# A change to a kernel

A Trainium2 kernel in raw Bass. Each change is traced through the code before it is run; then its result is given, and at the end why.

## The inputs

From the reference program:

~~~python
kernel_name = 'mk_conv_preact_d4_conv_nchw16_r2_52a106'
~~~

The reference program's inputs, by name, type and shape:

~~~text
x: float32 [8, 16, 64, 64]
L0_conv_W: float32 [4, 4, 48, 48, 3, 3]
L0_conv_b: float32 [4, 4, 48]
L1_conv_weight: float32 [16, 16, 3, 3]
L2_conv_base_weight: float32 [16, 16, 9, 9]
L2_conv_spline_weight: float32 [16, 16, 9, 9, 8]
L2_conv_spline_scaler: float32 [16, 16, 9, 9]
L2_conv_bias_weight: float32 [16]
L3_conv_combinator: float32 [16, 144]
L3_conv_bias: float32 [16]
~~~

## The kernel

This version passes the check below. Parts that the changes do not touch are left out, as marked.

~~~python
from contextlib import ExitStack
import numpy as np
import concourse.bass as bass
from concourse import mybir
P = 128
C = 16
YI = 8
YB = 8
WD = 64
HT = 64
PW = WD + 2
PIX = YB * WD
B = 8
X_SPLIT = 5
OUT_SPLIT = 5
RING = 4
HALO = 2 * C
K3 = 3
NG = 3
KC = K3 * C
TAPS = 9
TRIPLE = 3
MAIN_TILES = NG * K3 * NG
TILES = MAIN_TILES + K3 * NG
FSLOTS = 8
BASES = 8
NJ = 2
FEATS = BASES + 1
CB_COLUMNS = 48
HALO_FEATS = 3
EDGE_TILES = HALO_FEATS
RING2 = 6
CHUNK = YB * PW
SLAB = CHUNK + 2 * PW
PIECE = 4 * CHUNK
KSLOT = 8 * CHUNK
SLOTS_K = 2
SLOTS_F = 3
SLOTS_S = 3
SLOTS_O = 4
RIGHT, UP, DOWN = range(3)
GN_EPS = 1e-5
class Count:
    def __init__(self):
        self.base, self.n = 0, 0
    def next(self):
        self.n += 1
        return self.base + self.n
    def enter(self, base):
        self.base, self.n = base, 0
class Cell:
    def __init__(self, k, n_in, outs):
        self.k, self.n_in, self.outs = k, n_in, outs
        self.m = m = len(outs)
        self.ry = {3: 2, 2: 4, 1: 8}[m]
        self.nb = HT // self.ry
        self.rows = m * self.ry * C
# ... lines 58 to 60 left out
        self.chunks = self.nb // YB
        self.kind = f"{n_in}{m}"
        self.pieces = 2 if self.kind == "33" else 1
        self.in_rows = 6 * C if self.kind == "12" else P
        self.dup_at = {"33": 2 * CHUNK, "13": 0, "22": 2 * CHUNK, "21": 2 * CHUNK}.get(self.kind)
def lattice():
    cells = []
    for col in range(4):
        for row in range(4):
            k = col * 4 + row
            n_in = 1 if col == 0 else 2 if row in (0, 3) else 3
            outs = []
            if col < 3:
                outs.append((RIGHT, k + 4, 0))
            elif row == 3:
                outs.append((RIGHT, None, 0))
            if row > 0 and col < 3:
                outs.append((UP, k + 3, 1))
            if row < 3:
                outs.append((DOWN, k + 1, 0 if col == 0 else 1 if row == 2 else 2))
            cells.append(Cell(k, n_in, outs))
    return cells
TERMS = {"33": [(0, 0, 0), (0, 1, 1), (0, 2, 2), (2 * CHUNK, 0, 3), (2 * CHUNK, 2, 4)],
         "13": [(0, 0, 0), (0, 2, 1)],
         "12": [(0, 0, 0), (0, 1, 1), (0, 2, 2)],
         "22": [(0, 0, 0), (0, 1, 1), (0, 2, 2), (2 * CHUNK, 0, 3), (2 * CHUNK, 2, 4)],
         "21": [(g * CHUNK, dx, g * K3 + dx) for g in range(2) for dx in range(K3)]
               + [(2 * CHUNK, 0, 6), (2 * CHUNK, 2, 7)],
         "31": [(g * CHUNK, dx, g * K3 + dx) for g in range(3) for dx in range(K3)]
               + [(3 * CHUNK, dx, 9 + dx) for dx in range(K3)]}
TILES_OF = {"33": 5, "13": 2, "12": 3, "22": 5, "21": 8, "31": 12}
SPLIT = {"33": 4 * CHUNK, "13": 4 * CHUNK, "12": 2 * CHUNK, "22": 4 * CHUNK, "21": 3 * CHUNK, "31": 4 * CHUNK}
W_AT = {5: 0, 9: 0, 6: 960, 10: 960, 0: 1920, 3: 1920, 1: 2688, 2: 3072,
        4: 3456, 8: 3456, 7: 4736, 11: 4736, 13: 6016, 14: 0, 12: 9216, 15: 9216}
WA_SIZE = 9216 + 2 * 8 * P
Z_AT, Z_SIZE = 6016, 3072
def kernel_rows(cell):
    ry = cell.ry
    k16 = C
    for g in range(cell.n_in):
        if cell.kind == "33" and g < 2 or cell.kind == "12":
            for r in range(ry):
                yield g, r, g * 4 * k16 + r * k16, 3, 0, 0, 3, 0
        elif cell.kind in ("33", "13"):
            tile = 3 if cell.kind == "33" else 0
            for r in range(ry):
                yield g, r, r * k16, 3, 0, 0, 1, tile
                yield g, r, 4 * k16 + r * k16, 3, 0, 1, 1, tile
                yield g, r, r * k16, 3, 0, 2, 1, tile + 1
        else:
            base, tile = (g * 4 * k16, 0) if cell.kind == "22" else (0, g * K3)
            for r in range(ry):
                first, last = max(r - 1, 0), min(r + 1, ry - 1)
                yield g, r, base + first * k16, last - first + 1, first - r + 1, 0, 3, tile
            for side, r, ky in ((0, 0, 0), (1, ry - 1, 2)):
                row = g * 2 * k16 + side * k16
                if cell.kind == "31":
                    yield g, r, row, 1, ky, 0, 3, 9
                else:
                    tile_b = 3 if cell.kind == "22" else 6
                    yield g, r, row, 1, ky, 0, 1, tile_b
                    yield g, r, 4 * k16 + row, 1, ky, 1, 1, tile_b
                    yield g, r, row, 1, ky, 2, 1, tile_b + 1
def banded_rows():
    for r in range(YI):
        first, last = max(r - 1, 0), min(r + 1, YI - 1)
        yield r, first * C, last - first + 1, first - r + 1
def input_loads(cell):
    ry, nq = cell.ry, cell.nq
    def halos(g, top, bottom, col):
        if nq > 1:
            yield top, C, col + CHUNK, nq - 1, g, ry - 1, 0, 0
        yield top, C, col, 1, g, YI - 1, 0, -1
        if nq > 1:
            yield bottom, C, col, nq - 1, g, 0, 1, 0
        yield bottom, C, col + (nq - 1) * CHUNK, 1, g, 0, 0, 1
    if cell.kind in ("33", "13", "12"):
        for g in range(cell.n_in):
            row, col = (0, cell.run) if g == 2 else (g * 4 * C, 0)
            yield row + C, ry * C, col, nq, g, 0, 0, 0
            yield from halos(g, row, row + C + ry * C, col)
    else:
        own = 1 if cell.kind == "22" else cell.n_in
        for g in range(cell.n_in):
            if cell.kind == "22":
                yield g * 4 * C, ry * C, 0, nq, g, 0, 0, 0
            else:
# ... lines 148 to 150 left out
def build(nc, x, l0w, l0b, l1w, l2base, l2spline, l2scale, l2bias, l3w, l3bias, consts, out):
    F32, F32R = mybir.dt.float32, mybir.dt.float32r
    ALU, ACT = mybir.AluOpType, mybir.ActivationFunctionType
    cells = lattice()
    NC = len(cells)
    STEPS = NC * B
# ... lines 157 to 160 left out
    for cell in cells:
# ... lines 162 to 169 left out
    TOTP, TOTCH = pieces_before[-1], chunks_before[-1]
    dups_before = [0]
    for cell in cells:
        for b in range(B * cell.pieces):
            dups_before.append(dups_before[-1] + (cell.dup_at is not None))
    def piece_step(i):
        return max(s for s in range(STEPS) if pieces_before[s] <= i)
    def chunks_to(i):
        s = piece_step(i)
        return chunks_before[s] + cells[s // B].chunks * (i - pieces_before[s] + 1) // cells[s // B].pieces
    def piece_slot(i):
        return (i + 2) % SLOTS_F
    T_AT = [TOTP, TOTP + 2 * B, TOTP + 2 * B + EDGE_TILES + FEATS * B]
    O_AT = {1: TOTCH, 3: TOTCH + B}
    TURNS = ["cell0", "cell1"]
    TURN_STEPS = {}
# ... lines 186 to 191 left out
    TURN_AT = {name: n + 1 for n, name in enumerate(TURNS)}
    TP_DMAS = {"circular": 2, "conv": 2, "kan": 2}
    for cell in cells:
# ... lines 195 to 200 left out
    ORDER = [("rows", 0), ("rows", 1)]
    for b in range(B):
        ORDER += [("halo", b)] + ([("rows", b + 2)] if b + 2 < B else [])
    ORDER_AT = {tile: n + 1 for n, tile in enumerate(ORDER)}
    DIN = [nc.dram_tensor(f"lattice_in{cell.k}", (B, cell.n_in * P, SLAB), F32, kind="Internal").ap()
           for cell in cells]
    TP = {f"cell{cell.k}": nc.dram_tensor(f"taps_cell{cell.k}", (2, cell.n_in, KC, K3 * cell.m * C), F32,
                                          kind="Internal").ap() for cell in cells}
    for name, columns in (("circular", KC), ("conv", KC), ("kan", FEATS * KC)):
        TP[name] = nc.dram_tensor(f"taps_{name}", (2, 1, KC, columns), F32, kind="Internal").ap()
    ctx = ExitStack()
    with ctx:
        def sb(name, shape, dt=F32):
            return ctx.enter_context(nc.sbuf_tensor(name, shape, dt))
        def sem(name):
            return ctx.enter_context(nc.semaphore(name))
        X = sb("X", [P, B, PIX])
        S = sb("S", [P, 28 * CHUNK])
        F = sb("F", [P, SLOTS_F * 2 * PIECE], F32R)
        WA = sb("WA", [P, WA_SIZE], F32R)
        W1 = sb("W1", [P, 2, 4, P], F32R)
        W3 = sb("W3", [P, 2, 6, P], F32R)
        KS = sb("KS", [P, 1782])
        RAW = [sb(f"RAW{i}", [NG * C, NG * C * 9]) for i in range(2)]
        RAW_ONE = [sb(f"RAW_ONE{i}", [C, C * 9]) for i in range(2)]
        WT = sb("WT", [KC, 2, TAPS * NG * C], F32R)
        KAN = sb("KAN", [P, FEATS * K3, KC])
        G = sb("G", [P, P])
        CB = sb("CB", [P, CB_COLUMNS])
        IDF = sb("IDF", [NG * C, NG * C])
        BN_IN = sb("BN_IN", [NG * C, C])
        BN_REP = sb("BN_REP", [NG * C, YI, C])
        BIAS = sb("BIAS", [P, NC])
        OB_IN = sb("OB_IN", [2, C])
        OB_REP = sb("OB_REP", [2, YI, C])
        OB = sb("OB", [P, 2])
        STATS = sb("STATS", [P, B, 6])
        MV = sb("MV", [P, B, 2])
        GM = sb("GM", [P, B, 2])
        NV = sb("NV", [P, B])
        VE = sb("VE", [P, B])
        OWN = CB[:, BASES + 5 + YI:BASES + 5 + 2 * YI]
        REP = CB[:, BASES + 5 + 2 * YI:BASES + 5 + 2 * YI + C]
        NHALF = sb("NHALF", [P, B])
        RS = sb("RS", [P, B])
        NBI = sb("NBI", [P, B])
        flat = S[:, :]
        TS = CHUNK
        def carve(k, rows=YB):
            at = int(k * TS)
            return flat[:, at:at + rows * PW].rearrange("p (y w) -> p y w", w=PW)
        KR = flat[:, 0:SLOTS_K * KSLOT].rearrange("p (q f) -> p q f", q=SLOTS_K)
        ST = flat[:, SLOTS_K * KSLOT:28 * TS].rearrange("p (z f) -> p z f", z=SLOTS_S)
        XS = KS[:, 0:SLOTS_S * TS].rearrange("p (z y w) -> p z y w", z=SLOTS_S, w=PW)
        FP = F[:, :].rearrange("p (s a f) -> p s a f", s=SLOTS_F, a=2)
        F8 = F[:, 0:FSLOTS * 2 * TS].rearrange("p (s a y w) -> p s a y w", s=FSLOTS, a=2, w=PW)
        SPARE = F[0:3 * HALO, FSLOTS * 2 * TS:12 * 2 * TS].rearrange("p (a f) -> p a f", a=2)
        HS = flat[:, 0:4 * TS].rearrange("p (a y w) -> p a y w", a=4, w=PW)
        HF = flat[:, 0:4 * TS].rearrange("p (a f) -> p a f", a=4)
        H1 = [carve(r) for r in range(RING)]
        ZERO = carve(4)
        NS = [carve(8), carve(9)]
        NS3 = NS + [carve(5), carve(6)]
        NS1 = [carve(10 + r * (YB + 2) / YB, YB + 2) for r in range(RING)]
        UA = [carve(10 + i) for i in range(3)]
        TA = [carve(13 + i) for i in range(3)]
        TB = [carve(16 + i) for i in range(3)]
        A2 = [carve(19 + i) for i in range(3)]
        B2 = [carve(22 + i) for i in range(3)]
        FT = [carve(25 + i) for i in range(3)]
        def cell_weights(cell):
            n = 2 * TILES_OF[cell.kind] * cell.rows
            return WA[:, W_AT[cell.k]:W_AT[cell.k] + n].rearrange("p (a t m) -> p a t m", a=2, m=cell.rows)
        W2 = WA[:, 0:2 * TILES * P].rearrange("p (a t m) -> p a t m", a=2, m=P)
        PB = [ctx.enter_context(nc.psum_tensor(f"PB{i}", [P, 512], F32)) for i in range(8)]
        OUT_BANK = PB[0:2]
        RING_BANK = PB[3:7]
        BIAS_BANK = PB[0]
        STAT_BANK = PB[2]
        TR_BANK = PB[7]
        RUN = (YB - 1) * PW
# ... lines 282 to 294 left out
        lo_part = sem("lo_part")
# ... lines 296 to 315 left out
        hi_ready = sem("hi_ready")
# ... lines 317 to 336 left out
        XV = X[:, :, :].rearrange("p b (y x) -> p b y x", x=WD)
        def ximg(b):
            return X[:, bass.ds(b, 1), :].rearrange("p a (y x) -> p (a y) x", x=WD)
        def ximg_flat(b):
            return X[:, bass.ds(b, 1), :].rearrange("p a n -> p (a n)")
        def flat2(a):
            return a.rearrange("p y w -> p (y w)")
        def pass_wait(eng, counter):
            eng.sem_inc(counter, 1)
        def raw_view(s):
            cell, q = cells[s // B], s % SLOTS_K
            if cell.kind == "33":
                i = pieces_before[s]
                halves = KR[:, q, :].rearrange("p (t f) -> p t f", t=2)
                return [halves[:, :, h * 2 * TS:(h + 1) * 2 * TS] for h in range(2)]
            return [KR[0:cell.in_rows, q, 0:SPLIT[cell.kind]]]
        def piece_view(s, h, part):
            cell, slot = cells[s // B], piece_slot(pieces_before[s] + h)
            to = FP[0:cell.in_rows, slot, part, 0:SPLIT[cell.kind]]
            return to.rearrange("p (t f) -> p t f", t=2) if cell.kind == "33" else to
        def staged(s):
            return ST[:, s % SLOTS_S, :]
        def tap_dmas(name):
            n_in = TP[name].shape[1]
            rows = KC if name == "kan" else C
            for part in range(2):
                for g in range(n_in):
                    if name == "kan":
                        yield TP[name][part, 0], WT[0:KC, part, :].bitcast(F32)
                        continue
                    columns = TP[name].shape[3]
                    src = WT[g * rows:(g + 1) * rows, part, 0:K3 * columns].bitcast(F32)
                    yield (TP[name][part, g].rearrange("(y c) t -> c y t", c=C),
                           src.rearrange("c (y t) -> c y t", y=K3))
        def spread(to, m, ry, row, rows, r, tile, n_tiles):
            dst = to[row:row + rows, tile:tile + n_tiles, :].bitcast(F32)
            return dst.rearrange("p d (o r c) -> p (d o) r c", r=ry, c=C)[:, :, r, :]
        def taps_of(name, part, g, ky, rows, m, d, n_d):
            src = TP[name][part, g, ky * C:ky * C + rows, d * m * C:(d + n_d) * m * C]
            return src.rearrange("y (q c) -> y q c", c=C)
        def cell_spread(cell):
            to = cell_weights(cell)
            for part in range(2):
                for g, r, row, n_ky, ky, d, n_d, tile in kernel_rows(cell):
                    yield (spread(to[:, part], cell.m, cell.ry, row, n_ky * C, r, tile, n_d),
                           taps_of(f"cell{cell.k}", part, g, ky, n_ky * C, cell.m, d, n_d))
        def single_spread(name, to):
            n_d = FEATS * K3 if name == "kan" else K3
            for part in range(2):
                for r, row, n_ky, ky in banded_rows():
                    yield (spread(to[:, part], 1, YI, row, n_ky * C, r, 0, n_d),
                           taps_of(name, part, 0, ky, n_ky * C, 1, 0, n_d))
                for side, r, ky in ((0, 0, 0), (1, YI - 1, 2)):
                    if name == "circular":
                        for d in range(K3):
                            yield (spread(to[:, part], 1, YI, d * HALO + side * C, C, r, K3, 1),
                                   taps_of(name, part, 0, ky, C, 1, d, 1))
                    elif name == "conv":
                        yield (spread(to[:, part], 1, YI, side * C, C, r, K3, K3),
                               taps_of(name, part, 0, ky, C, 1, 0, K3))
                    else:
                        for t in range(FEATS):
                            yield (spread(to[:, part], 1, YI, t % HALO_FEATS * HALO + side * C, C, r,
                                          MAIN_TILES + t // HALO_FEATS * K3, K3),
                                   taps_of(name, part, 0, ky, C, 1, t * K3, K3))
        def share(n, b, parts):
            b = min(max(b, 0), parts)
            return n * b // parts
        def dma_total(dmas):
            return 16 * len(list(dmas))
# ... lines 407 to 412 left out
        PAIR = 2 * FEATS
        ENTRIES = [(par, t) for par in range(2) for t in range(FEATS)]
        EDGES = [(0, FEATS + t) for t in range(HALO_FEATS)]
        BASES_PER_PAIR = 2 * BASES
        PER = FEATS + 3
        FEAT_LAG, HI_LAG, LO_LAG = 2, 3, 4
        TAIL_AT, UPDATE2_AT, TAIL2_AT, UPDATE_AT = 2, 7, 11, 16
        def halo_part(blk):
            return (slice(0, 3 * HALO), slice(1, WD + 1)) if blk == 1 else (slice(0, HALO), slice(0, PW))
        def image_slice(b):
            return slice(b, b + 1) if isinstance(b, int) else bass.ds(b, 1)
        def sections(eng, lag):
            yield True, 0, range(-EDGE_TILES, PAIR)
            with eng.Fori(1, B // 2) as i:
                yield False, i, range(PAIR)
            if lag:
                yield False, B // 2, range(lag)
        def entry(first, q):
            return EDGES[q + EDGE_TILES] if first and q < 0 else ENTRIES[q % PAIR]
        def bases_to(q):
            tiles = range(0, q + 1) if q >= 0 else range(q + 1, 0)
            n = sum(1 for k in tiles if ENTRIES[k % PAIR][1] < BASES)
            return n if q >= 0 else -n
        def basis_count(first, i, q):
            return i * BASES_PER_PAIR + (EDGE_TILES + (q + 1 if first and q < 0 else bases_to(q)))
        def tile_count(i, q):
            return i * PAIR + (EDGE_TILES + q + 1)
        def halo_tile(par, t):
            if par == 0 or t == 0:
                k = t if par == 0 else HALO_FEATS
                return SPARE[:, :, k * TS:(k + 1) * TS]
            return F8[0:3 * HALO, RING2 + t - 1].rearrange("p a y w -> p a (y w)")
        def tile_part(first, q, part):
            par, t = entry(first, q)
            if t >= FEATS:
                return halo_tile(par, t - FEATS)[:, part].rearrange("p (y w) -> p y w", w=PW)
            return F8[:, q % RING2, part]
        def basis_parts(t):
            return P if t < BASES else (0, 3 * HALO, 3 * HALO, 2 * HALO)[t - BASES]
        LINKS_PER_IMAGE = 5
        PAIR_LINKS = PAIR + 2 * LINKS_PER_IMAGE
        @block.sync
        def _(sp):
# ... lines 456 to 459 left out
            def load_taps(k):
                sp.dma_start(RAW[k % 2][:, :], l0w[k // 4, k % 4].rearrange("o i k d -> o (i k d)"))\
                  .then_inc(raw_loaded[k % 2], 16)
# ... lines 463 to 491 left out
            def halo_block(blk, r):
# ... lines 493 to 502 left out
                for to, source in pieces:
                    sp.dma_start(to, source).then_inc(ring_loaded[r], 16)
            ov = out.rearrange("b c (yb yi) w -> b yi c yb w", yi=YI)
            for b in range(B):
# ... lines 507 to 543 left out
        def _(pool):
# ... lines 545 to 550 left out
            def norm(cols, images, n):
                pool.wait_ge(nv_ready, n)
                pass_wait(pool, passed["pool"])
                pool.tensor_tensor(RS[:, images], VE[:, cols], NHALF[:, cols], ALU.pow).then_inc(pool_norm, 1)
                pool.wait_ge(pool_norm, n)
                pass_wait(pool, passed["pool"])
                pool.tensor_tensor(NBI[:, images], GM[:, cols, 0], RS[:, images], ALU.mult).then_inc(norm_ready, 1)
            def store_taps(name):
                pool.wait_ge(turned_hi, TURN_AT[name])
                pool.wait_ge(turned_lo, TURN_AT[name])
                for dst, src in tap_dmas(name):
                    pool.dma_start(dst, src).then_inc(tp_stored, 16)
            def spread_cell(k, b, parts):
                if b == 0:
                    pool.wait_ge(tp_stored, tp_after[f"cell{k}"])
                dmas = list(cell_spread(cells[k]))
                for dst, src in dmas[share(len(dmas), b, parts):share(len(dmas), b + 1, parts)]:
                    pool.dma_start(dst, src).then_inc(w_loaded[k % 2], 16)
            def spread_single(name, to, loaded, b, parts):
                if b == 0:
                    pool.wait_ge(tp_stored, tp_after[name])
                dmas = list(single_spread(name, to))
                for dst, src in dmas[share(len(dmas), b, parts):share(len(dmas), b + 1, parts)]:
                    pool.dma_start(dst, src).then_inc(loaded, 16)
            def store_outputs(s):
                k, b = divmod(s, B)
                cell = cells[k]
                pool.wait_ge(evac_done, chunks_before[s + 1])
                for o, (_, to, group) in enumerate(cell.outs):
                    if to is None:
                        continue
                    rows = cell.ry * C
                    src = staged(s)[o * rows:(o + 1) * rows, 0:cell.run].rearrange("p (q f) -> p q f", f=CHUNK)
                    dst = DIN[to][b, group * P:(group + 1) * P, PW:PW + CHUNK]
                    dst = dst.rearrange("(q r) f -> r q f", q=cell.nq)
                    pool.dma_start(dst, src).then_inc(image_stored[b], 16)
# ... lines 587 to 592 left out
            SPL = kan_flat[:, o0:o1].rearrange("o (j a n s) -> o j a n s", j=NJ, a=9, n=9)
            SPF = kan_flat[:, o0:o1].rearrange("o (q s) -> o q s", s=BASES)
            SCL = kan_flat[:, o1:o2]
            BAS = kan_flat[:, o2:o3]
            BAV = BAS.rearrange("o (j a n) -> o j a n", j=NJ, a=9)
            SUM = SPF.rearrange("o (j a n) s -> o j a (n s)", j=NJ, a=9)
            TWO = kan_flat[:, o3:o3 + FEATS * 9 * NJ].rearrange("o (q j) -> o q j", j=NJ)
            def load_kan(groups):
                for g in groups:
                    js, rows = slice(g * NJ, (g + 1) * NJ), slice(C * g, C * (g + 1))
                    pool.dma_start(kan_flat[rows, o0:o1],
                                   l2spline[:, js].rearrange("o j a n s -> o (j a n s)")).then_inc(kan_loaded, 16)
                    pool.dma_start(SCL[rows], l2scale[:, js].rearrange("o j a n -> o (j a n)"))\
                        .then_inc(kan_loaded, 16)
                    pool.dma_start(BAS[rows], l2base[:, js].rearrange("o j a n -> o (j a n)")).then_inc(kan_loaded, 16)
            def kan_scale():
                pool.wait_ge(kan_loaded, 3 * 16 * (C // NJ))
                scl = SCL.rearrange("o (q s) -> o q s", s=1).broadcast_to([P, NJ * 81, BASES])
                pool.tensor_tensor(SPF, SPF, scl, ALU.mult).then_inc(pool_step, 1)
            def kan_sum(rows):
                for a in rows:
                    pool.wait_ge(pool_step, 2 * a - 1)
                    pool.tensor_tensor(SUM[:, :, 0], SUM[:, :, 0], SUM[:, :, a], ALU.add).then_inc(pool_step, 1)
                    pool.tensor_tensor(BAV[:, :, 0], BAV[:, :, 0], BAV[:, :, a], ALU.add).then_inc(pool_step, 1)
            def kan_order():
                pool.wait_ge(pool_step, 17)
                n = BASES * 9
                for j in range(NJ):
                    dst = TWO[:, 0:n, j].rearrange("o (s d k) -> o s d k", s=BASES, d=K3)
                    src = SPL[:, j, 0].rearrange("o (k d) s -> o s d k", d=K3)
                    pool.tensor_scalar(dst, src, -1.0 / 6.0, None, ALU.mult)
                    dst = TWO[:, n:n + 9, j].rearrange("o (d k) -> o d k", d=K3)
                    last = pool.tensor_copy(dst, BAV[:, j, 0].rearrange("o (k d) -> o d k", d=K3))
                last.then_inc(pool_step, 1)
            def kan_mask(groups):
                pool.wait_ge(pool_step, 18)
                kan = KAN[:, :, :].rearrange("o q (k c) -> o (q k) c", c=C)
                for g in groups:
                    last = pool.tensor_scalar(kan[:, :, g * NJ:(g + 1) * NJ], TWO, OWN[:, g:g + 1], None, ALU.mult)
                last.then_inc(kan_ready, 1)
            def clear_weights(first, last):
                pool.memset(WA[:, first:last].bitcast(F32), 0.0).then_inc(w_again, 1)
            store_taps("cell0")
            pool.wait_ge(w_clear, 1)
# ... lines 637 to 639 left out
            for b in range(B):
                pool.wait_ge(xn_ready, b + 1)
                pool.dma_start(DIN[0][b, :, PW:PW + CHUNK], flat2(XS[:, b % SLOTS_S])).then_inc(image_stored[b], 16)
            pool.wait_ge(w_clear, 2)
            for s in range(STEPS):
# ... lines 645 to 724 left out
        def basis_act(act, normalise):
            act.wait_ge(out_done, O_AT[3])
            for first, i, tiles in sections(act, HI_LAG):
                for e in tiles:
                    if not i is B // 2:
                        par, t = entry(first, e)
                        if t == 0:
                            if not first:
                                act.wait_ge(feat_ready, tile_count(i, (par - 1) * FEATS - 1))
                            normalise(NS[par][:, :, 1:WD + 1], i * 2 + par, i * 2 + (par + 2 + B)).then_inc(xn_ready, 1)
                            act.wait_ge(xn_ready, i * 2 + (2 * B + par + 1))
                        src, parts = (NS[par], P) if t < FEATS else (ZERO, 3 * HALO)
# ... lines 737 to 768 left out
        def _(act):
# ... lines 770 to 777 left out
            def turned_hi_part(name):
                columns = FEATS * KC if name == "kan" else K3 * TP[name].shape[3]
                rows = KC if name == "kan" else C * TP[name].shape[1]
                n = TURN_AT[name]
                if n > 1:
                    act.wait_ge(tp_stored, tp_after[TURNS[n - 2]])
                act.wait_ge(turned, n)
                act.activation(WT[0:rows, 0, 0:columns], TR_BANK[0:rows, 0:columns], ACT.Copy).then_inc(turned_hi, 1)
            def normalise(dst, b, n):
                act.wait_ge(norm_ready, n)
                return act.activation(dst, ximg(b), ACT.Identity, bias=NBI[:, bass.ds(b, 1)],
                                      scale=RS[:, bass.ds(b, 1)])
            def split_hi(s, h):
                i = pieces_before[s] + h
                if h == 0:
                    act.wait_ge(image_loaded[s % SLOTS_K], 16 * loads_before[s % SLOTS_K][s // SLOTS_K + 1])
                if i >= SLOTS_F:
                    act.wait_ge(out_done, chunks_to(i - SLOTS_F))
                act.activation(piece_view(s, h, 0), raw_view(s)[h], ACT.Copy).then_inc(hi_ready, 1)
            def evacuate(s, chunks):
                k, b = divmod(s, B)
                cell = cells[k]
                to = staged(s)[0:cell.rows].rearrange("p (y w) -> p y w", w=PW)
                for c in chunks:
                    n = chunks_before[s] + c
                    act.wait_ge(out_done, n + 1)
                    act.activation(to[:, c * YB:(c + 1) * YB, 1:WD + 1],
                                   RING_BANK[n % SLOTS_O][0:cell.rows, :].rearrange("p (y x) -> p y x", x=WD),
                                   ACT.Relu, bias=BIAS[0:cell.rows, k:k + 1]).then_inc(evac_done, 1)
# ... lines 807 to 818 left out
            for b in range(B):
                if b >= SLOTS_S:
                    act.wait_ge(image_stored[b - SLOTS_S], 16)
                normalise(XS[:, b % SLOTS_S, :, 1:WD + 1], b, 1).then_inc(xn_ready, 1)
            act.wait_ge(bias_ready, 1)
            split_hi(0, 0)
# ... lines 825 to 841 left out
            def split_rows(blk, b):
# ... lines 843 to 858 left out
                if blk == 1:
# ... lines 860 to 864 left out
                    for row, src in ((0, YB), (YB + 1, 1)):
                        last = act.activation(dst[:, row:row + 1], dst[:, src:src + 1], ACT.Copy)
                last.then_inc(xn_ready, 1)
                act.wait_ge(xn_ready, b + (blk * B + 1))
                act.activation(F8[:, r * 2, 0], dst[:, rows], ACT.Copy).then_inc(hi_ready, 1)
            def split_halo(blk, b):
                r = b % RING
                halo = H1[r] if blk == 1 else HS[:, r]
                loads = B // RING * 2 * K3 + (b // RING + 1) * 2 if blk == 3 else (b // RING + 1) * 2 * K3
                act.wait_ge(ring_loaded[r], loads * 16)
                rows, cols = halo_part(blk)
                act.activation(F8[rows, r * 2 + 1, 0, :, cols], halo[rows, :, cols], ACT.Copy)\
                   .then_inc(hi_ready, 1)
            act.wait_ge(scratch_clear, 1)
            act.wait_ge(added, B - 2)
            for tile, b in ORDER:
                split_rows(1, b) if tile == "rows" else split_halo(1, b)
            basis_act(act, normalise)
            for tile, b in ORDER:
                split_rows(3, b) if tile == "rows" else split_halo(3, b)
        @block.vector
        def _(dve):
            steps = Count()
            nc.vector.memset(WA[:, W_AT[0]:W_AT[2] + 384].bitcast(F32), 0.0)
            nc.vector.memset(WA[:, Z_AT:Z_AT + Z_SIZE].bitcast(F32), 0.0).then_inc(w_clear, 1)
            def turned_lo_part(name):
                columns = FEATS * KC if name == "kan" else K3 * TP[name].shape[3]
                rows = KC if name == "kan" else C * TP[name].shape[1]
                dve.wait_ge(turned_hi, TURN_AT[name])
                nc.vector.tensor_tensor(WT[0:rows, 1, 0:columns], TR_BANK[0:rows, 0:columns],
                                        WT[0:rows, 0, 0:columns].bitcast(F32), ALU.subtract).then_inc(turned_lo, 1)
# ... lines 896 to 902 left out
            pads = ST[:, :, :].rearrange("p z (y w) -> p (z y) w", w=PW)
            for col in (0, WD + 1):
                nc.vector.memset(XS[:, :, :, col:col + 1], 0.0)
                last = nc.vector.memset(pads[:, :, col:col + 1], 0.0)
            last.then_inc(f_clear, 1)
            nc.vector.memset(WA[:, 0:W_AT[0]].bitcast(F32), 0.0)
            nc.vector.memset(WA[:, W_AT[2] + 384:Z_AT].bitcast(F32), 0.0)
            nc.vector.memset(WA[:, W_AT[12]:WA_SIZE].bitcast(F32), 0.0)
            nc.vector.memset(W1[:, :, :, :].bitcast(F32), 0.0)
            nc.vector.memset(W3[:, :, :, :].bitcast(F32), 0.0).then_inc(w_clear, 1)
            turned_lo_part("cell1")
            for b in range(B):
                if b % 4 == 0:
# ... lines 916 to 924 left out
            def squares(cols):
                m, v = MV[:, cols, 0], MV[:, cols, 1]
                nc.vector.tensor_tensor(NV[:, cols], m, m, ALU.mult).then_inc(dve_step, 1)
                dve.wait_ge(dve_step, steps.next())
                nc.vector.scalar_tensor_tensor(v, v, GN_EPS, NV[:, cols], ALU.add, ALU.add).then_inc(mv_ready, 1)
            def group_stats(cols, n):
                dve.wait_ge(group_ready, n)
                g = GM[:, cols, :].rearrange("p b a -> p (b a)")
                nc.vector.tensor_scalar(g, STAT_BANK[:, 2 * cols.start:2 * cols.stop], -1.0, None, ALU.mult)\
                    .then_inc(dve_step, 1)
                dve.wait_ge(dve_step, steps.next())
                m, v = GM[:, cols, 0], GM[:, cols, 1]
                nc.vector.tensor_tensor(NV[:, cols], m, m, ALU.mult).then_inc(dve_step, 1)
                dve.wait_ge(dve_step, steps.next())
                nc.vector.scalar_tensor_tensor(VE[:, cols], NV[:, cols], -1.0, v, ALU.mult, ALU.subtract)\
                    .then_inc(nv_ready, 1)
            def image_stats(b, par):
                nc.vector.bn_stats(STATS[:, par], ximg_flat(b)).then_inc(dve_step, 1)
                dve.wait_ge(dve_step, steps.next())
                pass_wait(dve, passed["dve"])
                nc.vector.bn_aggr(MV[:, par], STATS[:, par]).then_inc(dve_step, 1)
                dve.wait_ge(dve_step, steps.next())
                squares(slice(par, par + 1))
            squares(slice(0, B))
            group_stats(slice(0, B), 1)
            dve.wait_ge(bias_done, 1)
            bank = BIAS_BANK[:, 0:NG * C].rearrange("p (a r g) -> p a r g", a=4, r=4)
            bias = BIAS[:, :].rearrange("p (a r) -> p a r", a=4)
            for g in range(NG):
                rows = slice(32 * g, 32 * (g + 1))
                nc.vector.tensor_copy(bias[rows, 0:3, 1:3], bank[rows, 0:3, 1:3, g])
            for r, groups in ((0, (RIGHT, DOWN)), (3, (RIGHT, UP))):
                for o, g in enumerate(groups):
                    rows = slice(64 * o, 64 * (o + 1))
                    nc.vector.tensor_copy(bias[rows, 0:3, r], bank[rows, 0:3, r, g])
            nc.vector.tensor_copy(bias[:, 3, 0:3], bank[:, 3, 0:3, DOWN])
            nc.vector.tensor_copy(bias[:, 3, 3:4], bank[:, 3, 3:4, RIGHT])
            nc.vector.tensor_copy(OB[:, :], BIAS_BANK[:, 64:66]).then_inc(bias_ready, 1)
            def split_lo(s):
                for h in range(cells[s // B].pieces):
                    dve.wait_ge(hi_ready, pieces_before[s] + h + 1)
                    cell, i = cells[s // B], pieces_before[s] + h
                    last = nc.vector.tensor_tensor(piece_view(s, h, 1), raw_view(s)[h],
                                                   piece_view(s, h, 0).bitcast(F32), ALU.subtract)
                    if cell.dup_at is not None:
                        first, end = cell.dup_at, SPLIT[cell.kind]
                        last.then_inc(lo_part, 1)
                        dve.wait_ge(lo_part, dups_before[i] + 1)
                        last = nc.vector.tensor_copy(FP[4 * C:P, piece_slot(i), :, first:end - 1],
                                                     FP[0:4 * C, piece_slot(i), :, first + 1:end])
                    last.then_inc(lo_ready, 1)
            def tail(b, par, blk):
                dve.wait_ge(norm_ready, b + (1 + blk * B))
                group_stats(slice(par, par + 1), b + (2 + blk * B))
            split_lo(0)
            for s in range(STEPS):
# ... lines 981 to 985 left out
                if k == NC - 1:
                    dve.wait_ge(evac_done, chunks_before[s + 1])
                    result = staged(s)[:, 0:TS].rearrange("p (y w) -> p y w", w=PW)
                    nc.vector.tensor_tensor(ximg(b), ximg(b), result[:, :, 1:WD + 1], ALU.add).then_inc(added, 1)
                    dve.wait_ge(added, b + 1)
                    pass_wait(dve, passed["dve"])
# ... lines 992 to 995 left out
            def split_rows(blk, b):
                r = b % RING
                src = NS1[r][:, 1:YB + 1] if blk == 1 else NS3[r]
                dve.wait_ge(hi_ready, T_AT[blk - 1] + ORDER_AT["rows", b])
                nc.vector.tensor_tensor(F8[:, r * 2, 1], src, F8[:, r * 2, 0].bitcast(F32), ALU.subtract)\
                    .then_inc(lo_ready, 1)
            def split_halo(blk, b):
                r = b % RING
                halo = H1[r] if blk == 1 else HS[:, r]
                dve.wait_ge(hi_ready, T_AT[blk - 1] + ORDER_AT["halo", b])
                rows, cols = halo_part(blk)
                nc.vector.tensor_tensor(F8[rows, r * 2 + 1, 1, :, cols], halo[rows, :, cols],
                                        F8[rows, r * 2 + 1, 0, :, cols].bitcast(F32), ALU.subtract)\
                    .then_inc(lo_ready, 1)
# ... lines 1010 to 1028 left out
                if tile == "rows":
# ... lines 1030 to 1100 left out
                if tile == "rows":
# ... lines 1102 to 1111 left out
        def _(pe):
            pe.wait_ge(const_loaded, 6 * 16)
            def group_means(par, n):
                pe.wait_ge(nv_ready, n - 1)
                pe.wait_ge(mv_ready, n)
                nc.tensor.matmul(STAT_BANK[:, 2 * par:2 * par + 2], G[:, :], MV[:, par, :],
                                 start=True, stop=True).then_inc(group_ready, 1)
            def turn(name):
                n = TURN_AT[name]
                if n > 1:
                    pe.wait_ge(turned_lo, n - 1)
                if name == "kan":
                    pe.wait_ge(kan_ready, 2)
                    for q in range(FEATS * K3):
                        last = nc.tensor.matmul(TR_BANK[0:KC, q * C:(q + 1) * C], KAN[:, q, :], REP,
                                                start=True, stop=True)
                elif name in ("circular", "conv"):
                    pe.wait_ge(single_loaded, 32)
                    raw = RAW_ONE[0][:, :].rearrange("o (c t) -> o t c", t=TAPS) if name == "circular" \
                        else RAW_ONE[1][:, :].rearrange("o (t c) -> o t c", t=TAPS)
                    for q in range(TAPS):
                        tap = TAPS - 1 - q if name == "circular" else q
                        last = nc.tensor.matmul(TR_BANK[0:C, q * C:(q + 1) * C], raw[:, tap, :], IDF[0:C, 0:C],
                                                start=True, stop=True)
                else:
                    k = int(name[4:])
                    cell = cells[k]
                    pe.wait_ge(raw_loaded[k % 2], 16 * (k // 2 + 1))
                    raw = RAW[k % 2][:, :].rearrange("o (i t) -> o t i", t=TAPS)
                    groups = [g for g, _, _ in cell.outs]
                    step = groups[1] - groups[0] if cell.m > 1 else 1
                    pick = IDF[:, :].rearrange("o (g c) -> o g c", c=C)[:, groups[0]:groups[-1] + 1:step]
                    co, rows = cell.m * C, cell.n_in * C
                    for q in range(TAPS):
                        last = nc.tensor.matmul(TR_BANK[0:rows, q * co:(q + 1) * co], raw[:, q, 0:rows], pick,
                                                start=True, stop=True)
                last.then_inc(turned, 1)
            ALL_DX = range(K3)
            PRODUCTS = ((0, 0), (0, 1), (1, 0))
            def convolve(bank, weights, terms, open_, close):
                todo = [(tile + i, slot, rows, dx, wp, fp) for tile, slot, rows, shifts in terms
                        for i, dx in enumerate(shifts) for wp, fp in PRODUCTS]
                for n, (tile, slot, rows, dx, wp, fp) in enumerate(todo):
                    if isinstance(slot, int):
                        moving = F8[0:rows, slot, fp]
                    else:
                        moving = slot[:, fp].rearrange("p (y w) -> p y w", w=PW)
                    last = nc.tensor.matmul(bank[:, :].rearrange("p (y x) -> p y x", x=WD),
                                            weights[0:rows, wp, tile, :], moving[:, :, dx:dx + WD],
                                            start=open_ and n == 0, stop=close and n == len(todo) - 1)
                return last
            def cell_step(s):
                k, b = divmod(s, B)
                cell = cells[k]
                weights = cell_weights(cell)
                if b == 0:
                    pe.wait_ge(w_loaded[k % 2], w_after[k])
                per_piece = cell.chunks // cell.pieces
                for h in range(cell.pieces):
                    i = pieces_before[s] + h
                    pe.wait_ge(hi_ready, i + 1)
                    pe.wait_ge(lo_ready, i + 1)
                    for c in range(per_piece):
                        n = chunks_before[s] + h * per_piece + c
                        if n >= SLOTS_O:
                            pe.wait_ge(evac_done, n - SLOTS_O + 1)
                        bank = RING_BANK[n % SLOTS_O][0:cell.rows, :].rearrange("p (y x) -> p y x", x=WD)
                        todo = [(at, dx, tile, wp, fp) for at, dx, tile in TERMS[cell.kind] for wp, fp in PRODUCTS]
                        for j, (at, dx, tile, wp, fp) in enumerate(todo):
                            rows = 6 * C if cell.kind == "12" or cell.kind == "31" and tile >= 9 else P
                            moving = FP[0:rows, piece_slot(i), fp, at + c * TS:at + (c + 1) * TS]
                            moving = moving.rearrange("p (y w) -> p y w", w=PW)
                            last = nc.tensor.matmul(bank, weights[0:rows, wp, tile, :], moving[:, :, dx:dx + WD],
                                                    start=j == 0, stop=j == len(todo) - 1)
                        last.then_inc(out_done, 1)
            turn("cell0")
            pe.wait_ge(bias_rep, 1)
            nc.tensor.matmul(BIAS_BANK[:, 0:NG * C], BN_REP[:, :, :].rearrange("k y c -> k (y c)"), IDF[:, :],
                             start=True, stop=True)
            nc.tensor.matmul(BIAS_BANK[:, 64:66], OB_REP[:, :, :].rearrange("k y c -> k (y c)"), IDF[0:2, 0:2],
                             start=True, stop=True).then_inc(bias_done, 1)
            turn("cell1")
            pe.wait_ge(mv_ready, 1)
            nc.tensor.matmul(STAT_BANK[:, 0:2 * B], G[:, :], MV[:, :, :].rearrange("p b a -> p (b a)"),
                             start=True, stop=True).then_inc(group_ready, 1)
            for s in range(STEPS):
# ... lines 1198 to 1204 left out
            def block_step(blk, b):
                par, slot = b % 2, b % RING * 2
                pe.wait_ge(hi_ready, T_AT[blk - 1] + ORDER_AT["halo", b])
                pe.wait_ge(lo_ready, T_AT[blk - 1] + ORDER_AT["halo", b])
                halo = (K3, slot + 1, 3 * HALO, (1,)) if blk == 1 else (K3, slot + 1, HALO, ALL_DX)
                convolve(OUT_BANK[par], W1 if blk == 1 else W3, [(0, slot, P, ALL_DX), halo], True, True)\
                    .then_inc(out_done, 1)
# ... lines 1212 to 1222 left out
            for first, i, tiles in sections(pe, 0):
                for q in tiles:
# ... lines 1225 to 1233 left out
                    if t == FEATS - 1:
                        for h in range(HALO_FEATS):
                            for k in range(q - t + HALO_FEATS * h, q - t + HALO_FEATS * (h + 1)):
                                pe.wait_ge(halo_rows[k % RING2], i * (PAIR // RING2 * 32) + (k // RING2 + 1) * 32)
                            term = (MAIN_TILES + h * K3, halo_tile(par, h), 3 * HALO, ALL_DX)
                            convolve(OUT_BANK[par], W2, [term], False, h == HALO_FEATS - 1).then_inc(tile_used, 1)
                    if q == 4 and not first:
                        group_means(1, i * 2 + (1 + 2 * B))
# ... lines 1242 to 1251 left out
_INS = ["x", "L0_conv_W", "L0_conv_b", "L1_conv_weight", "L2_conv_base_weight", "L2_conv_spline_weight",
# ... lines 1253 to 1259 left out
    at = P + NG * C
# ... lines 1261 to 1264 left out
    for side in range(2):
# ... lines 1266 to 1273 left out
    ky, k_c = np.arange(KC) // C, np.arange(KC) % C
# ... lines 1275 to 1277 left out
    rows = np.arange(3 * HALO)
# ... lines 1279 to 1283 left out
def kernel(**inputs):
# ... lines 1285 to 1288 left out
    for name in _INS:
        a = np.ascontiguousarray(inputs[name])
        arrays[f"in_{name}"] = a
        args.append(nc.dram_tensor(f"in_{name}", a.shape, mybir.dt.from_np(a.dtype), kind="ExternalInput").ap())
    consts = shape_constants()
    arrays["in_consts"] = consts
    args.append(nc.dram_tensor("in_consts", consts.shape, mybir.dt.float32, kind="ExternalInput").ap())
    out = nc.dram_tensor("out_0", (B, C, YI * YB, WD), mybir.dt.float32, kind="ExternalOutput").ap()
# ... lines 1297 to 1300 left out
~~~

## The check

Each version is built for the chip and then run in the instruction-level simulator with its race detector on. The run must end, and the outputs must be finite and agree with the reference within bounds. A version can fail by a data race, a semaphore race, a deadlock, NaN or inf, wrong values, a read of memory that it has not written, or a refusal by the build. The simulator fills memory that was never written with NaN and refuses most reads of bytes that still belong to an earlier tile.

## Change 1, to the kernel above

~~~diff
--- before.py
+++ after.py
@@ -80,47 +80,58 @@
                 outs.append((DOWN, k + 1, 0 if col == 0 else 1 if row == 2 else 2))
             cells.append(Cell(k, n_in, outs))
     return cells
-TERMS = {"33": [(0, 0, 0), (0, 1, 1), (0, 2, 2), (2 * CHUNK, 0, 3), (2 * CHUNK, 2, 4)],
-         "13": [(0, 0, 0), (0, 2, 1)],
-         "12": [(0, 0, 0), (0, 1, 1), (0, 2, 2)],
-         "22": [(0, 0, 0), (0, 1, 1), (0, 2, 2), (2 * CHUNK, 0, 3), (2 * CHUNK, 2, 4)],
-         "21": [(g * CHUNK, dx, g * K3 + dx) for g in range(2) for dx in range(K3)]
-               + [(2 * CHUNK, 0, 6), (2 * CHUNK, 2, 7)],
-         "31": [(g * CHUNK, dx, g * K3 + dx) for g in range(3) for dx in range(K3)]
-               + [(3 * CHUNK, dx, 9 + dx) for dx in range(K3)]}
-TILES_OF = {"33": 5, "13": 2, "12": 3, "22": 5, "21": 8, "31": 12}
+def plain_terms(at, dx, hi, lo):
+    return [(at, dx, hi, 0), (at, dx, hi, 1), (at, dx, lo, 0)]
+def packed_terms(at, hi, lo):
+    return [(at, dx, hi + dx, 1) for dx in range(K3)] + [(at, 1, lo, 0), (at, 2, lo + 1, 0)]
+def own_terms(n, lo):
+    return [term for g in range(n) for dx in range(K3)
+            for term in plain_terms(g * CHUNK, dx, g * K3 + dx, lo + g * K3 + dx)]
+TERMS = {"33": own_terms(1, 3) + packed_terms(2 * CHUNK, 6, 9),
+         "13": packed_terms(0, 0, 3),
+         "12": own_terms(1, 3),
+         "22": own_terms(1, 3) + packed_terms(2 * CHUNK, 6, 9),
+         "21": own_terms(2, 6) + packed_terms(2 * CHUNK, 12, 15),
+         "31": own_terms(3, 12) + [term for dx in range(K3) for term in plain_terms(3 * CHUNK, dx, 9 + dx, 21 + dx)]}
+TILES_OF = {"33": 11, "13": 5, "12": 6, "22": 11, "21": 17, "31": 24}
+OWN_LO = {"33": 3, "12": 3, "22": 3, "21": 6, "31": 12}
+PACKED_AT = {"33": (6, 9), "13": (0, 3), "22": (6, 9), "21": (12, 15)}
 SPLIT = {"33": 4 * CHUNK, "13": 4 * CHUNK, "12": 2 * CHUNK, "22": 4 * CHUNK, "21": 3 * CHUNK, "31": 4 * CHUNK}
-W_AT = {5: 0, 9: 0, 6: 960, 10: 960, 0: 1920, 3: 1920, 1: 2688, 2: 3072,
-        4: 3456, 8: 3456, 7: 4736, 11: 4736, 13: 6016, 14: 0, 12: 9216, 15: 9216}
-WA_SIZE = 9216 + 2 * 8 * P
-Z_AT, Z_SIZE = 6016, 3072
+W_AT = {5: 0, 9: 0, 6: 1056, 10: 1056, 0: 2112, 3: 2112, 1: 2880, 2: 3360,
+        4: 3840, 8: 3840, 7: 5248, 11: 5248, 13: 6656, 14: 0, 12: 9728, 15: 9728}
+WA_SIZE = 9728 + 17 * P
+Z_AT, Z_SIZE = 6656, 3072
+def packed_rows(cell, row, n_ky, ky, g, r):
+    hi, lo = PACKED_AT[cell.kind]
+    yield 0, g, r, row, n_ky, ky, 0, K3, hi
+    yield 0, g, r, 4 * C + row, n_ky, ky, 0, K3, hi
+    yield 1, g, r, row, n_ky, ky, 1, 1, lo
+    yield 1, g, r, 4 * C + row, n_ky, ky, 0, 1, lo
+    yield 1, g, r, row, n_ky, ky, 2, 1, lo + 1
 def kernel_rows(cell):
-    ry = cell.ry
-    k16 = C
+    ry, kind = cell.ry, cell.kind
     for g in range(cell.n_in):
-        if cell.kind == "33" and g < 2 or cell.kind == "12":
+        if kind == "33" and g < 2 or kind == "12":
+            for part in range(2):
+                for r in range(ry):
+                    yield part, g, r, g * 4 * C + r * C, 3, 0, 0, K3, part * OWN_LO[kind]
+        elif kind in ("33", "13"):
             for r in range(ry):
-                yield g, r, g * 4 * k16 + r * k16, 3, 0, 0, 3, 0
-        elif cell.kind in ("33", "13"):
-            tile = 3 if cell.kind == "33" else 0
-            for r in range(ry):
-                yield g, r, r * k16, 3, 0, 0, 1, tile
-                yield g, r, 4 * k16 + r * k16, 3, 0, 1, 1, tile
-                yield g, r, r * k16, 3, 0, 2, 1, tile + 1
+                yield from packed_rows(cell, r * C, 3, 0, g, r)
         else:
-            base, tile = (g * 4 * k16, 0) if cell.kind == "22" else (0, g * K3)
-            for r in range(ry):
-                first, last = max(r - 1, 0), min(r + 1, ry - 1)
-                yield g, r, base + first * k16, last - first + 1, first - r + 1, 0, 3, tile
+            base, tile = (g * 4 * C, 0) if kind == "22" else (0, g * K3)
+            for part in range(2):
+                for r in range(ry):
+                    first, last = max(r - 1, 0), min(r + 1, ry - 1)
+                    yield (part, g, r, base + first * C, last - first + 1, first - r + 1, 0, K3,
+                           tile + part * OWN_LO[kind])
             for side, r, ky in ((0, 0, 0), (1, ry - 1, 2)):
-                row = g * 2 * k16 + side * k16
-                if cell.kind == "31":
-                    yield g, r, row, 1, ky, 0, 3, 9
+                row = g * 2 * C + side * C
+                if kind == "31":
+                    for part in range(2):
+                        yield part, g, r, row, 1, ky, 0, K3, 9 + part * OWN_LO[kind]
                 else:
-                    tile_b = 3 if cell.kind == "22" else 6
-                    yield g, r, row, 1, ky, 0, 1, tile_b
-                    yield g, r, 4 * k16 + row, 1, ky, 1, 1, tile_b
-                    yield g, r, row, 1, ky, 2, 1, tile_b + 1
+                    yield from packed_rows(cell, row, 1, ky, g, r)
 def banded_rows():
     for r in range(YI):
         first, last = max(r - 1, 0), min(r + 1, YI - 1)
@@ -269,8 +280,8 @@
         B2 = [carve(22 + i) for i in range(3)]
         FT = [carve(25 + i) for i in range(3)]
         def cell_weights(cell):
-            n = 2 * TILES_OF[cell.kind] * cell.rows
-            return WA[:, W_AT[cell.k]:W_AT[cell.k] + n].rearrange("p (a t m) -> p a t m", a=2, m=cell.rows)
+            n = TILES_OF[cell.kind] * cell.rows
+            return WA[:, W_AT[cell.k]:W_AT[cell.k] + n].rearrange("p (t m) -> p t m", m=cell.rows)
         W2 = WA[:, 0:2 * TILES * P].rearrange("p (a t m) -> p a t m", a=2, m=P)
         PB = [ctx.enter_context(nc.psum_tensor(f"PB{i}", [P, 512], F32)) for i in range(8)]
         OUT_BANK = PB[0:2]
@@ -376,10 +387,9 @@
             return src.rearrange("y (q c) -> y q c", c=C)
         def cell_spread(cell):
             to = cell_weights(cell)
-            for part in range(2):
-                for g, r, row, n_ky, ky, d, n_d, tile in kernel_rows(cell):
-                    yield (spread(to[:, part], cell.m, cell.ry, row, n_ky * C, r, tile, n_d),
-                           taps_of(f"cell{cell.k}", part, g, ky, n_ky * C, cell.m, d, n_d))
+            for part, g, r, row, n_ky, ky, d, n_d, tile in kernel_rows(cell):
+                yield (spread(to, cell.m, cell.ry, row, n_ky * C, r, tile, n_d),
+                       taps_of(f"cell{cell.k}", part, g, ky, n_ky * C, cell.m, d, n_d))
         def single_spread(name, to):
             n_d = FEATS * K3 if name == "kan" else K3
             for part in range(2):
@@ -885,7 +895,7 @@
         @block.vector
         def _(dve):
             steps = Count()
-            nc.vector.memset(WA[:, W_AT[0]:W_AT[2] + 384].bitcast(F32), 0.0)
+            nc.vector.memset(WA[:, W_AT[0]:W_AT[2] + 480].bitcast(F32), 0.0)
             nc.vector.memset(WA[:, Z_AT:Z_AT + Z_SIZE].bitcast(F32), 0.0).then_inc(w_clear, 1)
             def turned_lo_part(name):
                 columns = FEATS * KC if name == "kan" else K3 * TP[name].shape[3]
@@ -906,7 +916,7 @@
                 last = nc.vector.memset(pads[:, :, col:col + 1], 0.0)
             last.then_inc(f_clear, 1)
             nc.vector.memset(WA[:, 0:W_AT[0]].bitcast(F32), 0.0)
-            nc.vector.memset(WA[:, W_AT[2] + 384:Z_AT].bitcast(F32), 0.0)
+            nc.vector.memset(WA[:, W_AT[2] + 480:Z_AT].bitcast(F32), 0.0)
             nc.vector.memset(WA[:, W_AT[12]:WA_SIZE].bitcast(F32), 0.0)
             nc.vector.memset(W1[:, :, :, :].bitcast(F32), 0.0)
             nc.vector.memset(W3[:, :, :, :].bitcast(F32), 0.0).then_inc(w_clear, 1)
@@ -969,9 +979,11 @@
                     if cell.dup_at is not None:
                         first, end = cell.dup_at, SPLIT[cell.kind]
                         last.then_inc(lo_part, 1)
+                        nc.vector.tensor_copy(FP[4 * C:P, piece_slot(i), 0, first + 1:end],
+                                              FP[0:4 * C, piece_slot(i), 0, first:end - 1])
                         dve.wait_ge(lo_part, dups_before[i] + 1)
-                        last = nc.vector.tensor_copy(FP[4 * C:P, piece_slot(i), :, first:end - 1],
-                                                     FP[0:4 * C, piece_slot(i), :, first + 1:end])
+                        last = nc.vector.tensor_copy(FP[4 * C:P, piece_slot(i), 1, first:end],
+                                                     FP[0:4 * C, piece_slot(i), 0, first:end])
                     last.then_inc(lo_ready, 1)
             def tail(b, par, blk):
                 dve.wait_ge(norm_ready, b + (1 + blk * B))
@@ -1176,12 +1188,12 @@
                         if n >= SLOTS_O:
                             pe.wait_ge(evac_done, n - SLOTS_O + 1)
                         bank = RING_BANK[n % SLOTS_O][0:cell.rows, :].rearrange("p (y x) -> p y x", x=WD)
-                        todo = [(at, dx, tile, wp, fp) for at, dx, tile in TERMS[cell.kind] for wp, fp in PRODUCTS]
-                        for j, (at, dx, tile, wp, fp) in enumerate(todo):
-                            rows = 6 * C if cell.kind == "12" or cell.kind == "31" and tile >= 9 else P
+                        todo = TERMS[cell.kind]
+                        for j, (at, dx, tile, fp) in enumerate(todo):
+                            rows = 6 * C if cell.kind == "12" or cell.kind == "31" and at == 3 * CHUNK else P
                             moving = FP[0:rows, piece_slot(i), fp, at + c * TS:at + (c + 1) * TS]
                             moving = moving.rearrange("p (y w) -> p y w", w=PW)
-                            last = nc.tensor.matmul(bank, weights[0:rows, wp, tile, :], moving[:, :, dx:dx + WD],
+                            last = nc.tensor.matmul(bank, weights[0:rows, tile, :], moving[:, :, dx:dx + WD],
                                                     start=j == 0, stop=j == len(todo) - 1)
                         last.then_inc(out_done, 1)
             turn("cell0")
~~~

### Trace

1. The hunks, in order.
- Tables: `TERMS` becomes `(at, dx, tile, fp)`; new `TILES_OF`, `OWN_LO`, `PACKED_AT`, `W_AT`, `WA_SIZE`, `Z_AT`; `kernel_rows` yields `part`. Touches the `WA` layout and the DMA counts on `w_loaded`.
- `cell_weights` and `cell_spread`: no part axis in `WA`.
- First `WA` memset ends at `W_AT[2] + 480`; the second starts there (`w_clear`).
- `split_lo`: two copies into `FP[64:128]`, parts 0 and 1, around the `lo_part` wait; `lo_ready`.
- `cell_step`: matmul list, `rows` test, weight index; `RING_BANK`, `out_done`.

2. Does the layout fit? Size is tiles × rows, with rows 96 for three outputs and 128 otherwise.
- "33": 11×96 = 1056, giving 0..1056 and 1056..2112.
- "12": 6×128 = 768, giving 2112..2880.
- "13": 5×96 = 480, giving 2880..3360 and 3360..3840.
- "22": 11×128 = 1408, giving 3840..5248 and 5248..6656.
- "31": 24×128 = 3072, giving 6656..9728 for cell 13 and 0..3072 for cell 14.
- "21": 17×128 = 2176, giving 9728..11904 = `WA_SIZE`.

The memsets cover 2112..3840, 6656..9728, 0..2112, 3840..6656 and 9728..11904, which is all of `WA`. `W2` needs 2×36×128 = 9216. `WA` grows by 640 floats, 2560 bytes a partition. The printed tensors sum to roughly 16384 (X) + 59136 (S) + 50688 (F) + 47616 (WA) + 10240 (W1, W3) + 7128 (KS) + 4608 (RAW) + 3456 (WT) + 5184 (KAN) + about 3 KB, near 207.5 KB. That is under about 208 KiB by slightly more than 5 KiB.

3. Cell 14 now covers 0..3072, which holds cells 5, 9, 6, 10, 0, 3, 1; the old range 0..3072 held the same set. The calls to `clear_weights` and the `w_after` counts lie in omitted lines and are not judged.

4. Is the arithmetic right? In the packed region, part 0 holds hi in rows 0:64 and, after the first copy, hi shifted right by one in rows 64:128. Part 1 holds lo in rows 0:64 and hi in rows 64:128.
- Terms `(at, dx, hi + dx, 1)`: `packed_rows` puts Wh[dx] in both halves, giving Wh·lo + Wh·hi for dx 0, 1, 2.
- Term `(at, 1, lo, 0)`: the upper half has Wl[1] against hi[x+1]; the lower half has Wl[0] against shifted[x+1] = hi[x].
- Term `(at, 2, lo + 1, 0)`: Wl[2] in the upper half, and zeros from the memset in the lower half.

All nine products appear once. For "31", hi tiles are 0..11 and lo tiles 12..23; the halo tiles 9+dx and 21+dx match `9 + part * OWN_LO`. The test `at == 3 * CHUNK` selects the 96-row terms. For "21", hi is 0..5, lo 6..11, packed 12..16. The products match the old scheme.

5. Which columns does the matmul read? `moving[:, :, dx:dx + WD]` on part 0 uses dx 1 and 2, so columns 1..65 of each row of 66. The first copy writes `first + 1:end` and skips only element `first`, column 0 of row 0, which `split_hi` wrote and no term reads. Part 1, rows 64:128, is written over `first:end` in full. Every value multiplied, even by zero weights, is copied from rows 0:64, so the change brings in no NaN.

6. Are the copies legal and ordered against their writers? Each has one SBUF input starting at partition 0 and an output at 64, non-overlapping, both `F32R`.
- First copy: it reads part 0 rows 0:64 and overwrites part 0 rows 64:128, both written by ScalarE in `split_hi`. `dve.wait_ge(hi_ready, pieces_before[s] + h + 1)` orders both.
- Second copy: it overwrites part 1 rows 64:128, which the subtract wrote. `dve.wait_ge(lo_part, dups_before[i] + 1)` precedes it. For cell 1, image 0, `dups_before` is 0 (cell 0 has no `dup_at`), so it waits for 1; image 1 waits for 2. One increment per piece keeps the count exact to the last piece.

7. The first copy against the subtract just before it. The subtract is `tensor_tensor(piece_view(s, h, 1), raw_view(s)[h], piece_view(s, h, 0).bitcast(F32), ...)`. For "13", `in_rows` is 128 and `SPLIT` is 2112, so it reads `FP[0:128, slot, 0, 0:2112]`. The new copy writes `FP[64:128, slot, 0, 1:2112]`, the same bytes. The copy stands after `last.then_inc(lo_part, 1)` but before `dve.wait_ge(lo_part, ...)`. The old code issued its write into part 0 only after that wait. So a read and a later overwrite on VectorE now have no semaphore between them. The Trainium skill, "VectorE: DVE Perf Modes", says an instruction that is not held starts before the earlier one ends. By its model, the copy's input starts in quadrant 0 as the subtract's did, but its output starts in quadrant 2 against the subtract's 0, so the chip would hold it. That page calls this a model without a vendor document, and no line of the kernel states the order. The write follows a read on an in-order queue, and the rows 64:128 of part 1 that a corrupted read would spoil are overwritten by the second copy. Values are therefore unaffected; the question is only whether the pair counts as unordered. A same-engine write after a read is the weaker candidate.

8. The first copy against TensorE. Its output, part 0 rows 64:128, is read by terms `(at, 1, lo, 0)` and `(at, 2, lo + 1, 0)`. The copy carries no increment. `lo_part` is raised by the subtract, not by this copy. `lo_ready` is raised by the second copy, and `pe.wait_ge(lo_ready, i + 1)` waits on that. The order thus rests on the second copy completing after the first. The Trainium skill, "PSUM — Partial Sum Buffer", states that the VectorE queue is strict FIFO, and the VectorE page describes one pipeline flushed per instruction. An increment at completion of the later copy then follows the earlier copy's writes, which closes this edge.

9. Slot reuse: piece i uses slot (i+2) % 3. `split_hi` waits `out_done >= chunks_to(i - SLOTS_F)` from i = 3, and both copies come after `hi_ready` of that piece, so TensorE's earlier reads are finished. `start=j == 0` and one `out_done` per chunk are unchanged.

10. Weighing. Layout, products, the initial memsets and the `lo_part` counts close on printed lines. One pair has lost its wait: the subtract's read of part 0 rows 64:128 and the first copy's write there, first met at cell 1, image 0 (s = 8, slot (8+2) % 3 = 1). The engines have deep pipelines, same-engine waits are often needed, and the removed ordering was explicit in the passing version. The only thing ordering it now is the hold model, which is no semaphore. Against that, the hazard is a write after a read on one FIFO queue. The overlap is certain on every schedule, 2111 columns on 64 partitions, and no line orders it. The forecast is a data race at that pair, with a pass as the close alternative.

Verdict before the run: it fails with a data race (chance of passing: 42 in 100).

### Result

The version failed with a data race.

~~~text
RaceCondition: Single-core race (core 0)
WRITE(F) without proper synchronization with prior op READ(F) which is DVE instruction #72, but this WRITE is only synchronized with DVE instructions through #69.
Prior Instruction I-5726 : DVE TensorTensor wait:S[hi_ready]>=9 out=[dt.float32r@F_set+6336:[[12672, 128], [1, 2112]]] in=[dt.float32@S_set:[[14784, 128], [1, 2112]], dt.float32@F_set+4224:[[12672, 128], [1, 2112]]] op=AluOpType.subtract  update:S[lo_part]++1
Current Instruction I-5727 : DVE TensorCopy out=[dt.float32r@F_set+815233:[[12672, 64], [1, 2111]]] in=[dt.float32r@F_set+4224:[[12672, 64], [1, 2111]]] 
~~~

## Trying a fix

Step 7 found this fault. The prior read of F is the subtract, instruction #72 (I-5726), which raises `lo_part`; the unordered write is the part 0 copy, I-5727, synchronized only through #69. A repair can put the existing `lo_part` wait before that copy.

~~~diff
--- before.py
+++ after.py
@@ -980,7 +980,7 @@
                         first, end = cell.dup_at, SPLIT[cell.kind]
                         last.then_inc(lo_part, 1)
+                        dve.wait_ge(lo_part, dups_before[i] + 1)
                         nc.vector.tensor_copy(FP[4 * C:P, piece_slot(i), 0, first + 1:end],
                                               FP[0:4 * C, piece_slot(i), 0, first:end - 1])
-                        dve.wait_ge(lo_part, dups_before[i] + 1)
                         last = nc.vector.tensor_copy(FP[4 * C:P, piece_slot(i), 1, first:end],
                                                      FP[0:4 * C, piece_slot(i), 0, first:end])
~~~

The subtract's increment now precedes both copies through one wait, so its read and its write of rows 64:128 are ordered. The copies touch disjoint output parts and only share a read, so they need no wait between them. Counts and space do not change. The remaining risk is the `lo_ready` increment covering the earlier copy by queue order, and the left-out `clear_weights` calls, whose ranges may not fit the new `WA` layout. Chance of passing: 80 in 100.

The patched version passed the check.

The run confirms the moved wait: the subtract's read and both copies are now ordered, with counts, layout and products unchanged, though the patched version was not run on a chip. The patch cures the fault. It gives up only the first copy's place ahead of the wait. The ranges in `clear_weights`, which the forecast left open as left-out lines, passed in the simulator. The printed lines show no second place to mend.

## Why change 1 failed

The deciding rule comes from the message: a VectorE write over bytes that an earlier VectorE instruction reads needs a wait or an explicit drain between the two; queue order does not count. In the original kernel the copy into part 0 stood behind the `lo_part` wait.

By the code, only the checker objects: a spoiled read could damage only partitions 64:128 of part 1 within `first:end`, which the second copy overwrites after the wait. Not run on a chip.

The trace in hindsight. Steps 7 and 10 decided it: they found the copy ahead of the `lo_part` wait and placed the pair at cell 1, image 0.

The result settles their doubt: the checker counts a VectorE write over bytes that an earlier VectorE instruction reads, with no wait or explicit drain between, as a race. Step 3 is wrong on one point: cell 1 now lies at 2880..3360, so cell 14's range 0..3072 holds only its first 192 columns, though the set of cells that it overlaps is unchanged. Step 3 left `clear_weights` and `w_after` to omitted lines; the patched version differs from the failing one only in the place of the wait, so they, the layout and the products of step 4 hold in the simulator. Step 8's edge, the first copy without its own increment, stands in the patched version too; it rests on VectorE queue order and passed the check, but was not run on a chip.

To carry over. When a change adds or moves a VectorE instruction above an existing same-engine wait, compare the bytes it writes with both the inputs and the output of the instruction that the wait covers, and the bytes it reads with that output.
